# A change to a kernel

A Trainium2 kernel in raw Bass. Each change is traced through the code before it is run; then its result is given, and at the end why.

## The inputs

From the reference program:

~~~python
kernel_name = 'mk_cond_resid_d2_seqx_r8_1a7272'
~~~

The reference program's inputs, by name, type and shape:

~~~text
x: float32 [32, 32, 256]
cond_2048: float32 [32, 256]
L1_cond_ada_w: float32 [256, 1536]
L1_cond_ada_b: float32 [1536]
L1_cond_qkv_w: float32 [256, 6144]
L1_cond_qkv_b: float32 [6144]
L1_cond_out_w: float32 [2048, 256]
L1_cond_out_b: float32 [256]
L1_cond_ffn_w1: float32 [256, 1024]
L1_cond_ffn_b1: float32 [1024]
L1_cond_ffn_w2: float32 [1024, 256]
L1_cond_ffn_b2: float32 [256]
~~~

## The kernel

This version passes the check below.

~~~python
from contextlib import ExitStack
import concourse.bass as bass
from concourse import mybir
F32 = mybir.dt.float32
F32R = mybir.dt.float32r
ALU = mybir.AluOpType
ACT = mybir.ActivationFunctionType
AX_X = mybir.AxisListType.X
P = 128
HALVES = 2
EPS = 1e-6
def cond_resid_block_kernel(nc, x, cond, ada_w, ada_b, qkv_w, qkv_b, out_w, out_b,
                            ffn_w1, ffn_b1, ffn_w2, ffn_b2, out):
    B, T, C = x.shape
    TOK = B * T
    CT = C // P
    INNER = out_w.shape[0]
    NH = INNER // P
    GH = 4
    NG = NH // GH
    NU = HALVES * NG
    HT = TOK // HALVES
    TG = HT // P
    QB = P // T
    MLP = ffn_w1.shape[1]
    MT = MLP // P
    ADA = ada_w.shape[1] // P
    SCALE = float(P) ** -0.5
    PIECE = 512
    UB = 2 * GH + TG
    assert T == 32 and HT == PIECE and GH * P == PIECE and CT == 2 and MT == 8 and NG == 4
    B_QKV, B_ADA = 0, 3 * NH
    B_V = 2 * NH
    B_OUT = B_ADA + ADA
    B_F1 = B_OUT + CT
    B_F2 = B_F1 + MT
    NBIAS = B_F2 + CT
    SHIFT1, SCALE1, GATE1, SHIFT2, SCALE2, GATE2 = range(6)
    ADA1 = 2 * CT
    CHUNKS = [(0, HT // 2), (HT // 2, HT // 2), (HT, HT)]
    NC = len(CHUNKS)
    NORMS = CHUNKS + [(0, HT), (HT, HT)]
    PE_BOTH = list(range(11, 32))
    DVE_LAGS = [list(range(11)), list(range(T))]
    DIAG_LAGS = PE_BOTH
    ND = len(DIAG_LAGS) * CT
    BY_ACT = [(d, ct) for d in range(len(DIAG_LAGS)) for ct in range(CT) if ct == 0 or d % 2]
    BY_POOL = [(d, 1) for d in range(0, len(DIAG_LAGS), 2)]
    STEPS_BEFORE = [0, CT * len(DVE_LAGS[0])]
    with ExitStack() as ctx:
        def sb(name, shape, dt=F32):
            return ctx.enter_context(nc.sbuf_tensor(name, shape, dt))
        def sem(name):
            return ctx.enter_context(nc.semaphore(name))
        x0 = sb("x0", [P, CT, TOK])
        xc = sb("xc", [P, CT, TOK])
        x1h = sb("x1h", [P, CT, TOK], F32R)
        x1l = sb("x1l", [P, CT, TOK], F32R)
        yacc = sb("yacc", [P, CT, TOK])
        raw = sb("raw", [P, 8 * PIECE])
        wh = sb("wh", [P, 8 * PIECE], F32R)
        wl = sb("wl", [P, 8 * PIECE], F32R)
        pool = sb("pool", [P, 16 * PIECE])
        pt = sb("pt", [P, GH, TG, P])
        oh = sb("oh", [P, GH, HT], F32R)
        ol = sb("ol", [P, GH, HT], F32R)
        sd = sb("sd", [P, PIECE])
        pe_ = sb("pexp", [P, PIECE])
        pn = sb("pnorm", [P, PIECE])
        ident = sb("ident", [P, P])
        ones = sb("ones", [P, P])
        rows = sb("rows", [NBIAS, P])
        crow = sb("crow", [B, C])
        bT = sb("bT", [P, NBIAS])
        condT = sb("condT", [P, CT, B])
        adaT = sb("adaT", [P, ADA, B])
        mx = sb("mx", [P, GH * TG])
        sm = sb("sm", [P, GH * TG])
        rc = sb("rc", [P, GH * TG])
        ve = sb("ve", [P, TG])
        rs = sb("rs", [P, TG])
        mhalf = sb("mhalf", [P, TG])
        vt = sb("vt", [P, TG, T])
        with nc.sbuf_tensor("diag", [P, ND, P], F32) as diag, \
                nc.sbuf_tensor("adaw", [P, CT, ada_w.shape[1]], F32) as adaw:
            pass
        hh = sb("hh", [P, MT, HT], F32R)
        hl = sb("hl", [P, MT, HT], F32R)
        q_sb = pool[:, 0:2048].rearrange("p (h t) -> p h t", h=GH)
        k_sb = pool[:, 2048:4096].rearrange("p (h t) -> p h t", h=GH)
        v_sb = pool[:, 4096:6144].rearrange("p (g n) -> p g n", g=TG)
        xtok = pool[:, 6144:8192].rearrange("p (n c) -> p n c", c=C)
        hf = q_sb
        sq2 = k_sb
        otok = v_sb
        banks = [ctx.enter_context(nc.psum_tensor(f"bank{i}", [P, 512], F32)) for i in range(8)]
        PB, S_BANK, OB, YB = banks[0:3], banks[3], banks[4:6], banks[6:8]
        s_x = [sem(f"x_chunk{n}_loaded") for n in range(NC)]
        s_row = [sem("cond_loaded"), sem("biases_loaded")]
        s_adaw = [sem("adaw_first_loaded"), sem("adaw_rest_loaded")]
        s_raw = [sem(f"raw_{n}_loaded") for n in ("q", "k", "v", "o")]
        s_const, s_id0, s_zero = sem("constants_set"), sem("ident_zeroed"), sem("pt_zeroed")
        s_condt, s_cond = sem("cond_transposed"), sem("cond_copied")
        s_bt, s_btc = sem("biases_transposed"), sem("biases_copied")
        s_xt = sem("x_transposed")
        s_xe = [sem("x_copied_v"), sem("x_copied_a"), sem("x_half1_copied")]
        s_diag = [sem("diagonals_by_scalar"), sem("diagonals_by_gpsimd")]
        s_cpe, s_cdve = sem("conv_pe_done"), sem("conv_dve_steps")
        s_adap, s_adat = sem("ada_product"), sem("ada_steps")
        s_in, s_mean, s_xm, s_sq = sem("ln_input"), sem("ln_mean"), sem("ln_centred"), sem("ln_squares")
        s_var, s_ve, s_rs, s_rb = sem("ln_var"), sem("ln_var_eps"), sem("ln_rstd"), sem("ln_rstd_spread")
        s_vt = sem("ln_var_transposed")
        s_sc, s_mod, s_x1f = sem("ln_scaled"), sem("ln_normed"), sem("x1_full")
        s_hi, s_lo = sem("x1_high"), sem("x1_low")
        s_whi = [sem(f"{n}_weights_high") for n in ("q", "k", "v", "o")]
        s_wlo = [sem(f"{n}_weights_low") for n in ("q", "k", "v", "o")]
        s_proj, s_ev = sem("projections"), sem("projections_copied")
        s_s, s_mx, s_sd, s_e = sem("scores"), sem("score_max"), sem("scores_less_max"), sem("exps")
        s_sum, s_rc, s_pn, s_pt = sem("exp_sums"), sem("sum_recips"), sem("probs"), sem("probs_transposed")
        s_pv, s_ohi, s_olo = sem("attn_out"), sem("attn_out_high"), sem("attn_out_low")
        s_y = sem("out_proj")
        s_res, s_xs, s_gt = sem("residual_gated"), sem("residuals_summed"), sem("ffn_gated")
        s_f1, s_hf, s_hhi = sem("ffn_hidden"), sem("gelu_done"), sem("hidden_high")
        s_hlo = (sem("hidden_low_even"), sem("hidden_low_odd"))
        s_f2, s_fin, s_ft = sem("ffn_out"), sem("result_ready"), sem("result_transposed")
        s_fe = (sem("result_copied_v"), sem("result_copied_a"))
        s_out = sem("stored")
        def part(t, ct, span):
            return t[:, ct, span[0]:span[0] + span[1]]
        def half(t, ct, n):
            return part(t, ct, (n * HT, HT))
        def by_batch(ap):
            return ap.rearrange("p (b t) -> p b t", t=T)
        def ada(chunk, ct, span):
            b0, nb = span[0] // T, span[1] // T
            return adaT[:, CT * chunk + ct, b0:b0 + nb].unsqueeze(2).to_broadcast([P, nb, T])
        def ln_in(n, ct):
            return part(xc if n < NC else yacc, ct, NORMS[n])
        def ln_c(n, ct):
            return part(yacc if n < NC else x0, ct, NORMS[n])
        def ln_sq(n, ct):
            if n < NC:
                return part(x0, ct, NORMS[n])
            return half(x0, ct, 1) if n == NC else sq2[:, ct, :]
        STAT_BANK = [S_BANK, OB[0], S_BANK, S_BANK, OB[0]]
        ADA_PARTS = [(0, ADA1), (ADA1, 2 * ADA1), (2 * ADA1, ADA)]
        ADA_BANKS = [PB[0][:, 0:ADA1 * B], OB[1][:, 0:ADA1 * B], OB[1][:, ADA1 * B:2 * ADA1 * B]]
        ADA_STEPS = [1, 3, 4]
        ALL, FRONT, BACK = slice(0, HT), slice(0, HT // 2), slice(HT // 2, HT)
        FFN2_PIECES = [(0, 0, YB[0][:, ALL], ALL), (0, 1, YB[1][:, ALL], ALL), (1, 0, YB[0][:, ALL], ALL),
                       (1, 1, YB[1][:, FRONT], FRONT), (1, 1, PB[0][:, FRONT], BACK)]
        x_v = x.rearrange("(n q) t c -> (q t) n c", q=QB)
        out_v = out.rearrange("(n q) t c -> (q t) n c", q=QB)
        qkv_v = qkv_w.rearrange("(k p) n -> p k n", p=P)
        block = ctx.enter_context(nc.Block())
        @block.sync
        def _(sp):
            def load_x(n):
                t0, nt = CHUNKS[n][0] // P, CHUNKS[n][1] // P
                sp.dma_start(xtok[:, t0:t0 + nt, :], x_v[:, t0:t0 + nt, :]).then_inc(s_x[n], 16)
            def load_adaw(i, c0, c1):
                sp.dma_start(adaw[:, :, c0:c1], ada_w.rearrange("(k p) n -> p k n", p=P)[:, :, c0:c1])\
                    .then_inc(s_adaw[i], 16)
            def load_qkv(U, i):
                if U:
                    sp.wait_ge(s_wlo[i], 2 * U)
                c0 = (U % NG) * PIECE + i * INNER
                sp.dma_start(raw[:, 1024 * i:1024 * (i + 1)].rearrange("p (k n) -> p k n", k=CT),
                             qkv_v[:, :, c0:c0 + PIECE]).then_inc(s_raw[i], 16)
            def load_out(U):
                if U:
                    sp.wait_ge(s_wlo[3], 2 * U)
                r0 = (U % NG) * PIECE
                sp.dma_start(raw[:, 3072:4096].rearrange("p (h n) -> p h n", h=GH),
                             out_w[r0:r0 + PIECE, :].rearrange("(h p) n -> p h n", p=P)).then_inc(s_raw[3], 16)
            load_x(0)
            load_x(1)
            load_adaw(0, 0, ADA1 * P)
            for at, src in ((B_QKV, qkv_b), (B_ADA, ada_b), (B_OUT, out_b), (B_F1, ffn_b1), (B_F2, ffn_b2)):
                n = src.shape[0] // P
                sp.dma_start(rows[at:at + n, :], src.rearrange("(n p) -> n p", p=P)).then_inc(s_row[1], 16)
            for i in range(3):
                load_qkv(0, i)
            load_x(2)
            load_out(0)
            load_adaw(1, ADA1 * P, ADA * P)
            for U in range(1, NU):
                for i in range(3):
                    load_qkv(U, i)
                load_out(U)
            w1_v = ffn_w1.rearrange("(k p) n -> p k n", p=P)
            w2_v = ffn_w2.rearrange("(k p) n -> p k n", p=P)
            for i in range(4):
                sp.wait_ge(s_wlo[i], 2 * NU)
                dst = raw[:, 1024 * i:1024 * (i + 1)]
                if i < 2:
                    sp.dma_start(dst, w1_v[:, i, :]).then_inc(s_raw[i], 16)
                else:
                    sp.dma_start(dst.rearrange("p (k n) -> p k n", k=4), w2_v[:, 4 * (i - 2):4 * (i - 1), :])\
                        .then_inc(s_raw[i], 16)
            for n in range(2 * HALVES):
                sp.wait_ge(s_fe[n % 2], n // 2 + 1)
                sp.dma_start(out_v[:, 2 * n:2 * n + 2, :],
                             otok[:, n, :].rearrange("p (m c) -> p m c", c=C)).then_inc(s_out, 16)
            sp.wait_ge(s_out, 16 * 2 * HALVES)
        @block.gpsimd
        def _(g):
            g.memset(ident[:, :], 0.0).then_inc(s_id0, 1)
            g.wait_ge(s_id0, 1)
            g.affine_select(out=ident[:, :], in_=ident[:, :], compare_op=ALU.not_equal, fill=1.0,
                            base=0, pattern=[[-1, P]], channel_multiplier=1).then_inc(s_const, 1)
            g.memset(ones[:, :], 1.0 / C).then_inc(s_const, 1)
            g.memset(mhalf[:, :], -0.5).then_inc(s_const, 1)
            g.wait_ge(s_const, 3)
            g.wait_ge(s_cond, 1)
            for d, ct in BY_POOL:
                j = DIAG_LAGS[d]
                g.tensor_scalar(diag[:, CT * d + ct, :], ident[:, :], condT[:, ct, T - 1 - j:T - j], 0.0,
                                ALU.mult, ALU.add).then_inc(s_diag[1], 1)
            def low_part(U, p):
                i, cols = p // 2, slice(PIECE * p, PIECE * (p + 1))
                g.wait_ge(s_whi[i], 2 * U + p % 2 + 1)
                g.tensor_tensor(wl[:, cols], raw[:, cols], wh[:, cols].bitcast(F32), ALU.subtract)\
                    .then_inc(s_wlo[i], 1)
            def low_parts(U, i):
                low_part(U, 2 * i)
                low_part(U, 2 * i + 1)
            def rstd(n):
                nt = NORMS[n][1] // P
                g.wait_ge(s_ve, n + 1)
                g.tensor_tensor(rs[:, 0:nt], ve[:, 0:nt], mhalf[:, 0:nt], ALU.pow).then_inc(s_rs, 1)
            g.wait_ge(s_in, CT)
            low_parts(0, 0)
            low_part(0, 2)
            rstd(0)
            low_part(0, 3)
            g.wait_ge(s_lo, CT)
            low_parts(0, 2)
            rstd(1)
            g.memset(pt[:, :, :, :], 0.0).then_inc(s_zero, 1)
            low_parts(0, 3)
            for i in range(3):
                low_parts(1, i)
            for U in range(1, NU):
                if U == 3:
                    rstd(2)
                if U == 5:
                    rstd(3)
                low_parts(U + 1, 0)
                low_parts(U + 1, 1)
                low_parts(U, 3)
                low_parts(U + 1, 2)
            def hidden_low(n, m):
                g.wait_ge(s_hhi, MT * n + m + 1)
                g.tensor_tensor(hl[:, m, :], hf[:, m % 4, :], hh[:, m, :].bitcast(F32), ALU.subtract)\
                    .then_inc(s_hlo[0], 1)
            for m in (0, 2):
                hidden_low(0, m)
            low_parts(NU, 3)
            for m in (4, 6):
                hidden_low(0, m)
            rstd(4)
            for m in (0, 2, 4, 6):
                hidden_low(1, m)
        @block.scalar
        def _(a):
            a.dma_start(crow[:, :], cond).then_inc(s_row[0], 16)
            def high_parts(U, i):
                a.wait_ge(s_raw[i], 16 * (U + 1))
                if U and i < 3:
                    a.wait_ge(s_proj, UB * (U - 1) + (4 * (i + 1) if U > 1 else 6 + 2 * (i + 1)))
                elif U:
                    a.wait_ge(s_y, CT * U)
                for p in (2 * i, 2 * i + 1):
                    cols = slice(PIECE * p, PIECE * (p + 1))
                    a.activation(wh[:, cols], raw[:, cols], ACT.Copy).then_inc(s_whi[i], 1)
            def diagonals(n0, n1):
                for d, ct in BY_ACT[n0:n1]:
                    j = DIAG_LAGS[d]
                    a.activation(diag[:, CT * d + ct, :], ident[:, :], ACT.Copy,
                                 scale=condT[:, ct, T - 1 - j:T - j]).then_inc(s_diag[0], 1)
            a.wait_ge(s_const, 3)
            a.activation(rs[:, :], mhalf[:, :], ACT.Copy)
            a.wait_ge(s_cond, 1)
            diagonals(0, 2)
            for n in range(2):
                a.wait_ge(s_xt, n + 1)
                a.activation(part(x0, 1, CHUNKS[n]), (OB, YB)[n][1][:, 0:256], ACT.Copy).then_inc(s_xe[1], 1)
            diagonals(2, len(BY_ACT))
            a.wait_ge(s_bt, 1)
            a.activation(bT[:, :], PB[2][:, 0:NBIAS], ACT.Copy).then_inc(s_btc, 1)
            for i in range(3):
                high_parts(0, i)
            def squares(n):
                for ct in range(CT):
                    a.wait_ge(s_xm, CT * n + ct + 1)
                    a.activation(ln_sq(n, ct), ln_c(n, ct), ACT.Square).then_inc(s_sq, 1)
            def x1_high(n):
                for ct in range(CT):
                    a.wait_ge(s_x1f, CT * n + ct + 1)
                    a.activation(part(x1h, ct, NORMS[n]), ln_c(n, ct), ACT.Copy).then_inc(s_hi, 1)
            def bias(U, w, h):
                row = B_QKV + NH * w + GH * (U % NG) + h
                return bT[:, row:row + 1]
            def evac(U, j):
                a.wait_ge(s_proj, UB * U + j + 1)
                src = PB[j % 3][:, :]
                if j < 2 * GH:
                    a.activation((q_sb if j < GH else k_sb)[:, j % GH, :], src, ACT.Identity,
                                 bias=bias(U, j // GH, j % GH)).then_inc(s_ev, 1)
                else:
                    a.activation(v_sb[:, j - 2 * GH, :], src, ACT.Copy).then_inc(s_ev, 1)
            def evac_chunk(j):
                chunk, i = divmod(j, 6)
                t0, nt = CHUNKS[chunk]
                a.wait_ge(s_proj, j + 1)
                if i < 4:
                    for h in range(2):
                        head = 2 * (i % 2) + h
                        m = a.activation((q_sb if i < 2 else k_sb)[:, head, t0:t0 + nt],
                                         PB[j % 3][:, nt * h:nt * (h + 1)], ACT.Identity,
                                         bias=bias(0, i // 2, head))
                    m.then_inc(s_ev, 1)
                else:
                    a.activation(v_sb[:, t0 // P + i - 4, :], PB[j % 3][:, :], ACT.Copy).then_inc(s_ev, 1)
            def exps(U):
                a.wait_ge(s_sd, U + 1)
                a.activation(pe_[:, :], sd[:, :], ACT.Exp, scale=SCALE).then_inc(s_e, 1)
            def o_high(U, h):
                a.wait_ge(s_pv, GH * U + h + 1)
                a.activation(oh[:, h, :], OB[h % 2][:, :], ACT.Identity, bias=bias(U, 2, h)).then_inc(s_ohi, 1)
            squares(0)
            squares(1)
            x1_high(0)
            for ct in range(CT):
                a.wait_ge(s_xt, 3 + ct)
                a.activation(half(x0, ct, 1), YB[ct][:, :], ACT.Copy).then_inc(s_xe[2], 1)
            evac_chunk(0)
            evac_chunk(1)
            evac_chunk(2)
            x1_high(1)
            for j in range(3, UB):
                if j == UB - 1:
                    exps(0)
                evac_chunk(j)
                if j == 6:
                    high_parts(0, 3)
                if j == 8:
                    high_parts(1, 0)
                if j == 10:
                    high_parts(1, 1)
            high_parts(1, 2)
            for U in range(1, NU):
                for j in range(4):
                    evac(U, j)
                o_high(U - 1, 0)
                o_high(U - 1, 1)
                if U == 3:
                    squares(2)
                if U == 5:
                    squares(3)
                evac(U, 4)
                o_high(U - 1, 2)
                high_parts(U + 1, 0)
                o_high(U - 1, 3)
                if U == 3:
                    x1_high(2)
                if U == 5:
                    x1_high(3)
                for j in (5, 6, 7, 8):
                    evac(U, j)
                high_parts(U + 1, 1)
                exps(U)
                evac(U, 9)
                high_parts(U, 3)
                evac(U, 10)
                evac(U, 11)
                high_parts(U + 1, 2)
            def hidden(n, m):
                a.wait_ge(s_f1, MT * n + m + 1)
                if MT * n + m >= 4:
                    a.wait_ge(s_hlo[m % 2], (MT * n + m - 4) // 2 + 1)
                a.activation(hf[:, m % 4, :], PB[m % 3][:, :], ACT.Gelu,
                             bias=bT[:, B_F1 + m:B_F1 + m + 1]).then_inc(s_hf, 1)
                a.wait_ge(s_hf, MT * n + m + 1)
                a.activation(hh[:, m, :], hf[:, m % 4, :], ACT.Copy).then_inc(s_hhi, 1)
            hidden(0, 0)
            hidden(0, 1)
            hidden(0, 2)
            o_high(NU - 1, 0)
            o_high(NU - 1, 1)
            hidden(0, 3)
            o_high(NU - 1, 2)
            o_high(NU - 1, 3)
            high_parts(NU, 3)
            hidden(0, 4)
            hidden(0, 5)
            squares(4)
            hidden(0, 6)
            hidden(0, 7)
            x1_high(4)
            for m in range(MT):
                hidden(1, m)
            for n in range(HALVES):
                a.wait_ge(s_ft, 2 * n + 2)
                a.activation(otok[:, 2 * n + 1, :], OB[1][:, :], ACT.Copy).then_inc(s_fe[1], 1)
        @block.vector
        def _(v):
            v.wait_ge(s_condt, 1)
            v.tensor_copy(condT[:, :, :], S_BANK[:, 0:CT * B].rearrange("p (k b) -> p k b", k=CT))\
                .then_inc(s_cond, 1)
            for n in range(2):
                v.wait_ge(s_xt, n + 1)
                v.tensor_copy(part(x0, 0, CHUNKS[n]), (OB, YB)[n][0][:, 0:256]).then_inc(s_xe[0], 1)
            def conv(n, i0, i1):
                for i in range(i0, i1):
                    j = DVE_LAGS[n][i]
                    for ct in range(CT):
                        xs = by_batch(half(x0, ct, n))
                        acc = by_batch(half(xc, ct, n))
                        w = condT[:, ct, T - 1 - j:T - j]
                        if i:
                            v.wait_ge(s_cdve, STEPS_BEFORE[n] + CT * (i - 1) + ct + 1)
                        m = v.scalar_tensor_tensor(out=acc[:, :, j:], in0=xs[:, :, :T - j], scalar=w,
                                                   in1=(acc if i else xs)[:, :, j:], op0=ALU.mult, op1=ALU.add)
                        if n == 1 and i == T - 1:
                            m.then_inc(s_in, 1)
                        else:
                            m.then_inc(s_cdve, 1)
            def conv_sum(n):
                v.wait_ge(s_cdve, STEPS_BEFORE[1])
                for ct in range(CT):
                    v.wait_ge(s_cpe, ct + 1)
                    acc = by_batch(part(xc, ct, CHUNKS[n]))[:, :, PE_BOTH[0]:]
                    v.tensor_tensor(acc, acc, by_batch(YB[ct][:, :])[:, 8 * n:8 * n + 8, PE_BOTH[0]:], ALU.add)\
                        .then_inc(s_in, 1)
            def centre(n):
                v.wait_ge(s_mean, n + 1)
                v.wait_ge(s_in, CT * (n + 1))
                for ct in range(CT):
                    v.tensor_tensor(ln_c(n, ct), ln_in(n, ct), STAT_BANK[n][:, 0:NORMS[n][1]], ALU.subtract)\
                        .then_inc(s_xm, 1)
            def scale_up(n):
                for ct in range(CT):
                    v.wait_ge(s_sq, CT * n + ct + 1)
                    c = by_batch(ln_c(n, ct))
                    v.tensor_tensor(c, c, ada(SCALE1 if n < NC else SCALE2, ct, NORMS[n]), ALU.mult)\
                        .then_inc(s_sc, 1)
            def var_eps(n):
                v.wait_ge(s_var, n + 1)
                if n < 2:
                    nt = NORMS[n][1] // P
                    v.tensor_scalar(ve[:, 0:nt], STAT_BANK[n][:, 0:nt], EPS, None, ALU.add).then_inc(s_ve, 1)
                else:
                    v.transpose(vt[:, :, :], STAT_BANK[n][:, 0:P].rearrange("p (k r) -> p k r", r=T))\
                        .then_inc(s_vt, 1)
                    v.wait_ge(s_vt, n - 1)
                    v.tensor_scalar(ve[:, :], vt[:, :, 0:1].rearrange("p k r -> p (k r)"), EPS, None, ALU.add)\
                        .then_inc(s_ve, 1)
            def norm(n):
                v.wait_ge(s_rb, n + 1)
                v.wait_ge(s_sc, CT * (n + 1))
                for ct in range(CT):
                    v.tensor_tensor(ln_c(n, ct), ln_c(n, ct), STAT_BANK[n][:, 0:NORMS[n][1]], ALU.mult)\
                        .then_inc(s_mod, 1)
            def shift(n):
                for ct in range(CT):
                    v.wait_ge(s_mod, CT * n + ct + 1)
                    c = by_batch(ln_c(n, ct))
                    v.tensor_tensor(c, c, ada(SHIFT1 if n < NC else SHIFT2, ct, NORMS[n]), ALU.add)\
                        .then_inc(s_x1f, 1)
            def x1_low(n):
                for ct in range(CT):
                    v.wait_ge(s_hi, CT * n + ct + 1)
                    v.tensor_tensor(part(x1l, ct, NORMS[n]), ln_c(n, ct),
                                    part(x1h, ct, NORMS[n]).bitcast(F32), ALU.subtract).then_inc(s_lo, 1)
            def modulation(i):
                (m0, m1), n = ADA_PARTS[i], ADA_PARTS[i][1] - ADA_PARTS[i][0]
                v.wait_ge(s_adap, 3 if i else 1)
                v.tensor_tensor(adaT[:, m0:m1, :], ADA_BANKS[i][:, 0:n * B].rearrange("p (m b) -> p m b", b=B),
                                bT[:, B_ADA + m0:B_ADA + m1].unsqueeze(2).to_broadcast([P, n, B]),
                                ALU.add).then_inc(s_adat, 1)
            def one_plus(i, scale):
                v.wait_ge(s_adat, ADA_STEPS[i])
                sc = adaT[:, CT * scale:CT * (scale + 1), :]
                v.tensor_scalar(sc, sc, 1.0, None, ALU.add).then_inc(s_adat, 1)
                v.wait_ge(s_adat, ADA_STEPS[i] + 1)
            def softmax_front(U):
                scores = S_BANK[:, :].rearrange("p (n k) -> p n k", k=T)
                v.wait_ge(s_s, U + 1)
                v.tensor_reduce(mx[:, :], scores, AX_X, ALU.max).then_inc(s_mx, 1)
                v.wait_ge(s_mx, U + 1)
                v.tensor_tensor(sd[:, :].rearrange("p (n k) -> p n k", k=T), scores,
                                mx[:, :].unsqueeze(2).to_broadcast([P, GH * TG, T]), ALU.subtract)\
                    .then_inc(s_sd, 1)
            def softmax_probs(U):
                e3 = pe_[:, :].rearrange("p (n k) -> p n k", k=T)
                v.wait_ge(s_e, U + 1)
                v.tensor_reduce(sm[:, :], e3, AX_X, ALU.add).then_inc(s_sum, 1)
                v.wait_ge(s_sum, U + 1)
                v.reciprocal(rc[:, :], sm[:, :]).then_inc(s_rc, 1)
                v.wait_ge(s_rc, U + 1)
                v.tensor_tensor(pn[:, :].rearrange("p (n k) -> p n k", k=T), e3,
                                rc[:, :].unsqueeze(2).to_broadcast([P, GH * TG, T]), ALU.mult)\
                    .then_inc(s_pn, 1)
            def softmax_transpose(U, heads=slice(0, GH)):
                v.wait_ge(s_pn, U + 1)
                cols = slice(heads.start * TG * T, heads.stop * TG * T)
                for b in range(QB):
                    rows_b = slice(T * b, T * (b + 1))
                    dst = pt[rows_b, heads, :, T * b:T * (b + 1)].rearrange("p h g q -> p (h g) q")
                    v.transpose(dst, pn[rows_b, cols].rearrange("p (n k) -> p n k", k=T)).then_inc(s_pt, 1)
            def o_low(U, h):
                v.wait_ge(s_ohi, GH * U + h + 1)
                row = B_V + GH * (U % NG) + h
                v.scalar_tensor_tensor(out=ol[:, h, :], in0=OB[h % 2][:, :], scalar=bT[:, row:row + 1],
                                       in1=oh[:, h, :].bitcast(F32), op0=ALU.add, op1=ALU.subtract)\
                    .then_inc(s_olo, 1)
            def residual(n):
                span = NORMS[NC + n]
                for ct in range(CT):
                    v.wait_ge(s_y, CT * (NG * (n + 1) - 1) + ct + 1)
                    y = by_batch(half(yacc, ct, n))
                    v.scalar_tensor_tensor(out=y, in0=by_batch(YB[ct][:, :]),
                                           scalar=bT[:, B_OUT + ct:B_OUT + ct + 1],
                                           in1=ada(GATE1, ct, span), op0=ALU.add, op1=ALU.mult).then_inc(s_res, 1)
                for ct in range(CT):
                    v.wait_ge(s_res, CT * n + ct + 1)
                    v.tensor_tensor(half(yacc, ct, n), half(yacc, ct, n), half(xc, ct, n), ALU.add)\
                        .then_inc(s_in, 1)
            def residual_sum(n):
                for ct in range(CT):
                    v.wait_ge(s_in, CT * (NC + n) + ct + 1)
                    v.tensor_tensor(half(xc, ct, n), half(xc, ct, n), half(yacc, ct, n), ALU.add)\
                        .then_inc(s_xs, 1)
            v.wait_ge(s_cond, 1)
            v.wait_ge(s_xe[0], 2)
            v.wait_ge(s_xe[1], 2)
            conv(0, 0, len(DVE_LAGS[0]))
            conv_sum(0)
            conv_sum(1)
            centre(0)
            v.wait_ge(s_btc, 1)
            modulation(0)
            one_plus(0, SCALE1)
            scale_up(0)
            var_eps(0)
            centre(1)
            norm(0)
            shift(0)
            x1_low(0)
            scale_up(1)
            var_eps(1)
            norm(1)
            shift(1)
            x1_low(1)
            modulation(1)
            modulation(2)
            one_plus(2, SCALE2)
            v.wait_ge(s_xe[2], CT)
            conv(1, 0, 5)
            softmax_front(0)
            softmax_probs(0)
            v.wait_ge(s_zero, 1)
            softmax_transpose(0)
            conv(1, 5, 7)
            o_low(0, 0)
            o_low(0, 1)
            conv(1, 7, 8)
            o_low(0, 2)
            conv(1, 8, 9)
            o_low(0, 3)
            conv(1, 9, 17)
            softmax_front(1)
            softmax_probs(1)
            softmax_transpose(1)
            conv(1, 17, 19)
            o_low(1, 0)
            o_low(1, 1)
            conv(1, 19, 20)
            o_low(1, 2)
            conv(1, 20, 21)
            o_low(1, 3)
            conv(1, 21, T)
            softmax_front(2)
            softmax_probs(2)
            softmax_transpose(2)
            centre(2)
            o_low(2, 0)
            o_low(2, 1)
            scale_up(2)
            var_eps(2)
            o_low(2, 2)
            o_low(2, 3)
            norm(2)
            shift(2)
            x1_low(2)
            softmax_front(3)
            softmax_probs(3)
            softmax_transpose(3)
            for h in range(GH):
                o_low(3, h)
            residual(0)
            softmax_front(4)
            softmax_probs(4)
            softmax_transpose(4)
            centre(3)
            o_low(4, 0)
            o_low(4, 1)
            scale_up(3)
            var_eps(3)
            o_low(4, 2)
            o_low(4, 3)
            norm(3)
            shift(3)
            x1_low(3)
            softmax_front(5)
            softmax_probs(5)
            softmax_transpose(5)
            for h in range(GH):
                o_low(5, h)
            residual_sum(0)
            softmax_front(6)
            softmax_probs(6)
            softmax_transpose(6)
            for h in range(GH):
                o_low(6, h)
            softmax_front(7)
            softmax_probs(7)
            softmax_transpose(7, slice(0, 2))
            softmax_transpose(7, slice(2, GH))
            def hidden_low(n, m):
                v.wait_ge(s_hhi, MT * n + m + 1)
                v.tensor_tensor(hl[:, m, :], hf[:, m % 4, :], hh[:, m, :].bitcast(F32), ALU.subtract)\
                    .then_inc(s_hlo[1], 1)
            hidden_low(0, 1)
            o_low(7, 0)
            o_low(7, 1)
            hidden_low(0, 3)
            o_low(7, 2)
            o_low(7, 3)
            residual(1)
            hidden_low(0, 5)
            centre(4)
            scale_up(4)
            hidden_low(0, 7)
            var_eps(4)
            norm(4)
            shift(4)
            x1_low(4)
            residual_sum(1)
            def gated(piece):
                n, ct, bank, toks = FFN2_PIECES[piece]
                span = (n * HT + toks.start, toks.stop - toks.start)
                dst = part(x0, ct, span)
                v.wait_ge(s_f2, piece + 1)
                v.scalar_tensor_tensor(out=by_batch(dst), in0=by_batch(bank),
                                       scalar=bT[:, B_F2 + ct:B_F2 + ct + 1],
                                       in1=ada(GATE2, ct, span), op0=ALU.add, op1=ALU.mult)\
                    .then_inc(s_gt, 1)
                v.wait_ge(s_gt, piece + 1)
                v.wait_ge(s_xs, CT * n + ct + 1)
                v.tensor_tensor(dst, dst, part(xc, ct, span), ALU.add).then_inc(s_fin, 1)
            def store_copy(n):
                v.wait_ge(s_ft, 2 * n + 1)
                v.tensor_copy(otok[:, 2 * n, :], S_BANK[:, :]).then_inc(s_fe[0], 1)
            gated(0)
            gated(1)
            for m in (1, 3, 5, 7):
                hidden_low(1, m)
            store_copy(0)
            gated(2)
            gated(3)
            gated(4)
            store_copy(1)
        @block.tensor
        def _(pe):
            pe.wait_ge(s_const, 1)
            pe.wait_ge(s_row[0], 16)
            for ct in range(CT):
                m = pe.transpose(S_BANK[:, B * ct:B * (ct + 1)], crow[:, ct * P:(ct + 1) * P], ident[0:B, 0:B])
            m.then_inc(s_condt, 1)
            for n in range(2):
                t0, nt = CHUNKS[n][0] // P, CHUNKS[n][1] // P
                pe.wait_ge(s_x[n], 16)
                for ct in range(CT):
                    for t in range(nt):
                        m = pe.transpose((OB, YB)[n][ct][:, t * P:(t + 1) * P], xtok[:, t0 + t, ct * P:(ct + 1) * P], ident[:, :])
                m.then_inc(s_xt, 1)
            def conv_both(i0, i1):
                for i in range(i0, i1):
                    j = PE_BOTH[i]
                    for ct in range(CT):
                        if (i, ct) in BY_POOL:
                            pe.wait_ge(s_diag[1], BY_POOL.index((i, ct)) + 1)
                        else:
                            pe.wait_ge(s_diag[0], BY_ACT.index((i, ct)) + 1)
                        xs = by_batch(part(x0, ct, (0, HT)))
                        m = pe.matmul(by_batch(YB[ct][:, :])[:, :, j:], diag[:, CT * i + ct, :], xs[:, :, :T - j],
                                      start=(i == 0), stop=(i == len(PE_BOTH) - 1))
                        if i == len(PE_BOTH) - 1:
                            m.then_inc(s_cpe, 1)
            def mean(n):
                pe.wait_ge(s_const, 2)
                pe.wait_ge(s_in, CT * (n + 1))
                for ct in range(CT):
                    m = pe.matmul(STAT_BANK[n][:, 0:NORMS[n][1]], ones[:, :], ln_in(n, ct),
                                  start=(ct == 0), stop=(ct == CT - 1))
                m.then_inc(s_mean, 1)
            def var(n):
                pe.wait_ge(s_sq, CT * (n + 1))
                if n < 2:
                    for t in range(NORMS[n][1] // P):
                        for ct in range(CT):
                            m = pe.matmul(STAT_BANK[n][:, t:t + 1], ln_sq(n, ct)[:, t * P:(t + 1) * P],
                                          ones[:, 0:1], start=(ct == 0), stop=(ct == CT - 1))
                else:
                    for ct in range(CT):
                        for t in range(TG):
                            m = pe.matmul(STAT_BANK[n][T * t:T * (t + 1), 0:P], ones[:, 0:T],
                                          ln_sq(n, ct)[:, t * P:(t + 1) * P], start=(ct == 0), stop=(ct == CT - 1))
                m.then_inc(s_var, 1)
            def spread(n):
                pe.wait_ge(s_rs, n + 1)
                for k in range(NORMS[n][1] // P):
                    if n < 2:
                        dst = STAT_BANK[n][:, k * P:(k + 1) * P]
                    else:
                        dst = STAT_BANK[n][:, :].rearrange("p (t k r) -> p k t r", t=TG, r=T)[:, k]
                    m = pe.matmul(dst, rs[:, k:k + 1].to_broadcast([P, P]), ident[:, :], start=True, stop=True)
                m.then_inc(s_rb, 1)
            def modulation(i):
                m0, m1 = ADA_PARTS[i]
                for c in range(m0, m1):
                    for kt in range(CT):
                        m = pe.matmul(ADA_BANKS[i][:, (c - m0) * B:(c - m0 + 1) * B],
                                      adaw[:, kt, c * P:(c + 1) * P], condT[:, kt, :],
                                      start=(kt == 0), stop=(kt == CT - 1))
                m.then_inc(s_adap, 1)
            def three(dst, w_cols, act, start, stop):
                a_hi, a_lo = act
                pe.matmul(dst, wl[:, w_cols], a_hi, start=start, stop=False)
                pe.matmul(dst, wh[:, w_cols], a_lo, start=False, stop=False)
                return pe.matmul(dst, wh[:, w_cols], a_hi, start=False, stop=stop)
            def v_tile(dst, t0):
                tk = slice(t0, t0 + P)
                for kt in range(CT):
                    wc = slice(2048 + PIECE * kt, 2048 + PIECE * (kt + 1))
                    pe.matmul(dst, x1l[:, kt, tk], wh[:, wc], start=(kt == 0), stop=False)
                    pe.matmul(dst, x1h[:, kt, tk], wl[:, wc], start=False, stop=False)
                    m = pe.matmul(dst, x1h[:, kt, tk], wh[:, wc], start=False, stop=(kt == CT - 1))
                return m
            def project(U, js):
                n = U // NG
                toks = slice(n * HT, (n + 1) * HT)
                for j in js:
                    if j % GH == 0:
                        pe.wait_ge(s_wlo[j // GH], 2 * U + 2)
                    pe.wait_ge(s_ev, UB * U + j - 2)
                    dst = PB[j % 3][:, :]
                    if j < 2 * GH:
                        for kt in range(CT):
                            c0 = 1024 * (j // GH) + PIECE * kt + P * (j % GH)
                            m = three(dst, slice(c0, c0 + P), (x1h[:, kt, toks], x1l[:, kt, toks]),
                                      kt == 0, kt == CT - 1)
                    else:
                        m = v_tile(dst, n * HT + P * (j - 2 * GH))
                    m.then_inc(s_proj, 1)
            def project_chunk(chunk, tiles):
                t0, nt = CHUNKS[chunk]
                toks = slice(t0, t0 + nt)
                for i in tiles:
                    j = 6 * chunk + i
                    if i % 2 == 0:
                        pe.wait_ge(s_wlo[i // 2], 2)
                    if j >= 3:
                        pe.wait_ge(s_ev, j - 2)
                    if i < 4:
                        for h in range(2):
                            for kt in range(CT):
                                c0 = 1024 * (i // 2) + PIECE * kt + P * (2 * (i % 2) + h)
                                m = three(PB[j % 3][:, nt * h:nt * (h + 1)], slice(c0, c0 + P),
                                          (x1h[:, kt, toks], x1l[:, kt, toks]), kt == 0, kt == CT - 1)
                    else:
                        m = v_tile(PB[j % 3][:, :], t0 + P * (i - 4))
                    m.then_inc(s_proj, 1)
            def scores(U):
                pe.wait_ge(s_ev, UB * U + (2 * GH if U else 10))
                if U:
                    pe.wait_ge(s_sd, U)
                for h in range(GH):
                    for t in range(TG):
                        for b in range(QB):
                            c = t * P + b * T
                            m = pe.matmul(S_BANK[b * T:(b + 1) * T, (h * TG + t) * T:(h * TG + t + 1) * T],
                                          q_sb[:, h, c:c + T], k_sb[:, h, c:c + T], start=True, stop=True)
                m.then_inc(s_s, 1)
            def attend(U, h):
                if h == 0:
                    pe.wait_ge(s_pt, 4 * U + 4)
                    if U == 0:
                        pe.wait_ge(s_adat, ADA_STEPS[2])
                    pe.wait_ge(s_ev, UB * (U + 1))
                if h == 2 and U == NU - 1:
                    pe.wait_ge(s_pt, 4 * U + 8)
                if GH * U + h >= 2:
                    pe.wait_ge(s_olo, GH * U + h - 1)
                for t in range(TG):
                    m = pe.matmul(OB[h % 2][:, t * P:(t + 1) * P], v_sb[:, t, h * P:(h + 1) * P],
                                  pt[:, h, t, :], start=True, stop=True)
                m.then_inc(s_pv, 1)
            def out_proj(U, h):
                g = U % NG
                pe.wait_ge(s_olo, GH * U + h + 1)
                if h == 0:
                    pe.wait_ge(s_wlo[3], 2 * U + 2)
                    if U == NG:
                        pe.wait_ge(s_res, CT)
                for ct in range(CT):
                    c0 = 3072 + C * h + P * ct
                    m = three(YB[ct][:, :], slice(c0, c0 + P), (oh[:, h, :], ol[:, h, :]),
                              g == 0 and h == 0, g == NG - 1 and h == GH - 1)
                    if h == GH - 1:
                        m.then_inc(s_y, 1)
            pe.wait_ge(s_xe[0], 2)
            pe.wait_ge(s_xe[1], 2)
            conv_both(0, 14)
            pe.wait_ge(s_row[1], 16 * 5)
            pe.transpose(PB[2][:, 0:NBIAS], rows[:, :], ident[0:NBIAS, 0:NBIAS]).then_inc(s_bt, 1)
            conv_both(14, len(PE_BOTH))
            mean(0)
            pe.wait_ge(s_adaw[0], 16)
            modulation(0)
            var(0)
            mean(1)
            spread(0)
            pe.wait_ge(s_x[2], 16)
            for ct in range(CT):
                for t in range(TG):
                    m = pe.transpose(YB[ct][:, t * P:(t + 1) * P], xtok[:, TG + t, ct * P:(ct + 1) * P], ident[:, :])
                m.then_inc(s_xt, 1)
            pe.wait_ge(s_adaw[1], 16)
            modulation(1)
            pe.wait_ge(s_lo, CT)
            pe.wait_ge(s_adat, 2)
            project_chunk(0, (0,))
            var(1)
            project_chunk(0, (1, 2))
            spread(1)
            project_chunk(0, (3, 4, 5))
            modulation(2)
            pe.wait_ge(s_lo, CT * 2)
            project_chunk(1, range(0, 5))
            scores(0)
            project_chunk(1, (5,))
            for U in range(1, NU):
                ln = {3: 2, 5: 3}.get(U)
                if U == NG:
                    pe.wait_ge(s_lo, CT * NC)
                project(U, range(0, 3))
                if ln:
                    pe.wait_ge(s_sd, U)
                    mean(ln)
                project(U, (3,))
                attend(U - 1, 0)
                attend(U - 1, 1)
                project(U, (4,))
                attend(U - 1, 2)
                if ln:
                    var(ln)
                out_proj(U - 1, 0)
                attend(U - 1, 3)
                out_proj(U - 1, 1)
                if ln:
                    spread(ln)
                out_proj(U - 1, 2)
                out_proj(U - 1, 3)
                project(U, (5, 6, 7, 8))
                if ln:
                    pe.wait_ge(s_mod, CT * (ln + 1))
                scores(U)
                project(U, (9, 10, 11))
            def ffn1(n, tiles):
                toks = slice(n * HT, (n + 1) * HT)
                for i in tiles:
                    if i == 0:
                        pe.wait_ge(s_lo, CT * (NC + n + 1))
                        pe.wait_ge(s_wlo[0], 2 * NU + 2)
                        pe.wait_ge(s_wlo[1], 2 * NU + 2)
                    if n == 0 and i < 3:
                        pe.wait_ge(s_ev, UB * NU - 2 + i)
                    else:
                        pe.wait_ge(s_hf, MT * n + i - 2)
                    for kt in range(CT):
                        c0 = MLP * kt + P * i
                        m = three(PB[i % 3][:, :], slice(c0, c0 + P), (x1h[:, kt, toks], x1l[:, kt, toks]),
                                  kt == 0, kt == CT - 1)
                    m.then_inc(s_f1, 1)
            def ffn2(piece, k):
                n, ct, bank, toks = FFN2_PIECES[piece]
                pe.wait_ge(s_hlo[k % 2], (MT * n + k) // 2 + 1)
                c0 = 2048 + C * k + P * ct
                m = three(bank, slice(c0, c0 + P), (hh[:, k, toks], hl[:, k, toks]), k == 0, k == MT - 1)
                if k == MT - 1:
                    m.then_inc(s_f2, 1)
            def result_transposes(n, pair):
                pe.wait_ge(s_fin, CT * (n + 1) + n * pair)
                bank = (S_BANK, OB[1])[pair]
                if n:
                    pe.wait_ge(s_fe[pair], n)
                for i in range(2):
                    for ct in range(CT):
                        t = 2 * pair + i
                        m = pe.transpose(bank[:, C * i + P * ct:C * i + P * (ct + 1)],
                                         half(x0, ct, n)[:, t * P:(t + 1) * P], ident[:, :])
                m.then_inc(s_ft, 1)
            last = NU - 1
            ffn1(0, (0, 1, 2))
            attend(last, 0)
            attend(last, 1)
            ffn1(0, (3,))
            attend(last, 2)
            out_proj(last, 0)
            attend(last, 3)
            for h in (1, 2, 3):
                out_proj(last, h)
            ffn1(0, (4, 5))
            mean(4)
            ffn1(0, (6, 7))
            pe.wait_ge(s_wlo[2], 2 * NU + 2)
            pe.wait_ge(s_res, CT * HALVES)
            for k in range(MT):
                if k == MT // 2:
                    pe.wait_ge(s_wlo[3], 2 * NU + 2)
                ffn2(0, k)
                ffn2(1, k)
                if k == 0:
                    var(4)
                if k == 2:
                    spread(4)
            ffn1(1, range(MT))
            result_transposes(0, 0)
            result_transposes(0, 1)
            for piece in (2, 3):
                for k in range(MT):
                    ffn2(piece, k)
            for k in range(MT):
                ffn2(4, k)
                if k == MT - 3:
                    result_transposes(1, 0)
            result_transposes(1, 1)
_INS = ['x', 'cond_2048', 'L1_cond_ada_w', 'L1_cond_ada_b', 'L1_cond_qkv_w', 'L1_cond_qkv_b', 'L1_cond_out_w',
        'L1_cond_out_b', 'L1_cond_ffn_w1', 'L1_cond_ffn_b1', 'L1_cond_ffn_w2', 'L1_cond_ffn_b2']
_OUTS = [((32, 32, 256), 'float32')]
def kernel(**inputs):
    import numpy as _np
    import concourse.bacc as _bacc
    from concourse import mybir as _mybir
    from concourse.bass_utils import run_bass_kernel_spmd as _run
    nc = _bacc.Bacc("TRN2", target_bir_lowering=False, num_devices=1)
    arrays, args = {}, []
    for name in _INS:
        a = _np.ascontiguousarray(inputs[name])
        arrays[f"in_{name}_dram"] = a
        args.append(nc.dram_tensor(f"in_{name}_dram", a.shape, _mybir.dt.from_np(a.dtype), kind="ExternalInput").ap())
    for i, (shape, dtype) in enumerate(_OUTS):
        dt = _mybir.dt.from_np(_np.dtype(dtype))
        args.append(nc.dram_tensor(f"out_{i}_dram", shape, dt, kind="ExternalOutput").ap())
    cond_resid_block_kernel(nc, *args)
    r = _run(nc, [arrays], core_ids=[0])
    got = tuple(r.results[0][f"out_{i}_dram"] for i in range(len(_OUTS)))
    return got[0]
~~~

## The check

Each version is built for the chip and then run in the instruction-level simulator with its race detector on. The run must end, and the outputs must be finite and agree with the reference within bounds. A version can fail by a data race, a semaphore race, a deadlock, NaN or inf, wrong values, a read of memory that it has not written, or a refusal by the build. The simulator fills memory that was never written with NaN and refuses most reads of bytes that still belong to an earlier tile.

## Change 1, to the kernel above

~~~diff
--- before.py
+++ after.py
@@ -737,6 +737,9 @@
                                       adaw[:, kt, c * P:(c + 1) * P], condT[:, kt, :],
                                       start=(kt == 0), stop=(kt == CT - 1))
                 m.then_inc(s_adap, 1)
+            def keep_busy(count):
+                for _ in range(count):
+                    pe.matmul(PB[2][:, :], ones[:, :], raw[:, 0:PIECE], start=True, stop=True)
             def three(dst, w_cols, act, start, stop):
                 a_hi, a_lo = act
                 pe.matmul(dst, wl[:, w_cols], a_hi, start=start, stop=False)
@@ -828,19 +831,22 @@
             pe.wait_ge(s_row[1], 16 * 5)
             pe.transpose(PB[2][:, 0:NBIAS], rows[:, :], ident[0:NBIAS, 0:NBIAS]).then_inc(s_bt, 1)
             conv_both(14, len(PE_BOTH))
+            pe.wait_ge(s_raw[0], 16)
+            pe.wait_ge(s_btc, 1)
             mean(0)
             pe.wait_ge(s_adaw[0], 16)
             modulation(0)
             var(0)
             mean(1)
+            keep_busy(1)
             spread(0)
+            keep_busy(1)
             pe.wait_ge(s_x[2], 16)
             for ct in range(CT):
                 for t in range(TG):
                     m = pe.transpose(YB[ct][:, t * P:(t + 1) * P], xtok[:, TG + t, ct * P:(ct + 1) * P], ident[:, :])
                 m.then_inc(s_xt, 1)
-            pe.wait_ge(s_adaw[1], 16)
-            modulation(1)
+            keep_busy(2)
             pe.wait_ge(s_lo, CT)
             pe.wait_ge(s_adat, 2)
             project_chunk(0, (0,))
@@ -848,6 +854,8 @@
             project_chunk(0, (1, 2))
             spread(1)
             project_chunk(0, (3, 4, 5))
+            pe.wait_ge(s_adaw[1], 16)
+            modulation(1)
             modulation(2)
             pe.wait_ge(s_lo, CT * 2)
             project_chunk(1, range(0, 5))
~~~

### Trace

1. The hunks, in diff order.
 - `keep_busy(count)` is new: fp32 matmuls on PE, stationary `ones`, moving `raw[:, 0:PIECE]` (columns 0 to 511), output all 512 columns of `PB[2]`, no semaphore.
 - PE gains `pe.wait_ge(s_raw[0], 16)` and `pe.wait_ge(s_btc, 1)` before `mean(0)`.
 - `keep_busy(1)` is added after `mean(1)`, another after `spread(0)`.
 - `keep_busy(2)` stands where `pe.wait_ge(s_adaw[1], 16)` and `modulation(1)` were, before `pe.wait_ge(s_lo, CT)`.
 - That wait and `modulation(1)` (OB[1] columns 0 to 127, `s_adap`) move to just before `modulation(2)`.

2. Operands. `ones` is [128,128] F32 and `raw` is F32; the output is 512 fp32, one 2 KiB bank, which the Trainium skill's PSUM page gives as the limit for one matmul. No new allocation exists. Both operands are legal.

3. Are `ones` and `raw` written before the first read? `mean(0)` contains `pe.wait_ge(s_const, 2)` and already reads `ones`; the first `keep_busy` also follows `mean(1)`. On its own, a count of 2 after `affine_select` covers the `ones` memset only if gpsimd increments in order, but the use of `condT`-scaled diagonals settles it: `s_cond` work on gpsimd and ACT follows `wait_ge(s_const, 3)`, and PE waited for those diagonals. For `raw`, the first q load fills columns 0 to 1023 and increments `s_raw[0]` by 16; the PE wait for 16 needs the whole increment. First reads see written data.

4. Does `PB[2]` clash? The bias transpose writes it, and ACT reads it in `a.activation(bT[:, :], PB[2][:, 0:NBIAS], ACT.Copy).then_inc(s_btc, 1)`. The new `s_btc` wait puts every `keep_busy` after that read. The next user is `project_chunk(0, (1, 2))`, tile j=2, a PE write with `start` on its first matmuls; matmuls go in program order. ACT reads it only after `s_proj` reaches 3. Closed by `s_btc`.

5. Can the new waits hang? `s_bt` is raised before `conv_both(14, ...)`; ACT's diagonals precede its wait on `s_bt` and need only `s_cond`, `s_xt` and the like, all met earlier. So `s_btc` arrives. `load_qkv(0, 0)` has no wait since `if U:` is false. No cycle.

6. The move of `modulation(1)`. `s_adap` now goes 1, 2, 3 with the last two adjacent. DVE's `v.wait_ge(s_adap, 3 if i else 1)` wants 3 for parts 1 and 2, as before. Between the old and new places PE waits `s_adat` at 2 only, made by `modulation(0)` and `one_plus(0, SCALE1)`. OB[1] is rewritten by `attend(0, 1)` after `s_adat` reaches 4. `load_adaw(1, ...)` has no wait ahead of it, and `adaw` is overwritten by `hl` only in the FFN phase, far later. The move is sound.

7. Who overwrites `raw[:, 0:512]`? SP, after its unwaited loads, runs `load_qkv(1, 0)`: `sp.wait_ge(s_wlo[i], 2 * U)`, so `s_wlo[0] >= 2`, then a DMA into `raw[:, 0:1024]`. `s_wlo[0]` gets its two increments from gpsimd `low_parts(0, 0)`, which waits `s_in >= 2` and `s_whi[0]` 1 and 2. ACT's `high_parts(0, 0)` needs `s_raw[0]` and follows the `bT` copy. Is any of that after a `keep_busy`? `s_in >= 2` comes from `conv_sum(0)`, while the first `keep_busy` stands behind `mean(1)`, which wants `s_in >= 4`. The matmuls carry no increment, and the `s_wlo[0] >= 2` that SP waits for does not tell it that they have read.

8. The reverse order, DMA complete before the reads? That would need `s_raw[0] >= 32` reaching PE; it waits only for 16. Take the second call: `spread(0)` waits `s_rs >= 1`, from `rstd(0)`, which gpsimd issues after `low_parts(0, 0)` and `low_part(0, 2)`. Hence the release of the DMA is already under way, or met, about when that call and `keep_busy(2)` read columns 0 to 511. The Trainium skill's overview says engines run in parallel and only semaphores order them, and its DMA page makes the full completion count the ordering available. Neither side is ordered.

9. Values: the dummy products in `PB[2]` are dropped, so numbers would stay right; that does not remove the unordered read and write of `raw`.

10. Weighing: the PSUM side, the moved modulation and the waits hold. The DMA refill of `raw` for unit 1 against the `keep_busy` reads is a write-after-read with no edge, present on every schedule. The forecast is a data race on `raw[:, 0:512]`.

Verdict before the run: it fails with a data race (chance of passing: 5 in 100).

### Result

The version failed with a data race.

~~~text
RaceCondition: Single-core race (core 0)
READ(raw) without proper synchronization with prior op WRITE(raw) that updates raw_q_loaded to 32, but this READ only waited on raw_q_loaded >= 16. The prior op is SDMA packets on HWDGE queue of SP (qSPDynamicHW) engines 0,1,2,3,4,5,6,7,8,9,10,11,12,13,14,15 (#14 on engine 0).
Prior Instruction I-67 :  SP DMACopy wait:S[q_weights_low]>=2 out=[dt.float32@raw_set:[[4096, 128], [512, 2], [1, 512]]] in=[dt.float32@in_L1_cond_qkv_w_dram_set+512:[[6144, 128], [786432, 2], [1, 512]]] queue=qSPDynamicHW mode=Copy oob_is_err=True cce_op=AluOpType.bypass single_packet=False ant_dge_precooked=True  update:S[raw_q_loaded]+=16
Current Instruction I-1627 :  PE Matmult out=[dt.float32@bank2_set:[[512, 128], [1, 512]]] in=[dt.float32@raw_set:[[4096, 128], [1, 512]], dt.float32@ones_set:[[128, 128], [1, 128]]] start_tensor_calc=True stop_tensor_calc=True tile_size=(128, 128) tile_position=(0, 0) 
~~~

## Why change 1 failed

Another version passed the same check. Against the failing version:

~~~diff
--- before.py
+++ after.py
@@ -739,7 +739,7 @@
                 m.then_inc(s_adap, 1)
             def keep_busy(count):
                 for _ in range(count):
-                    pe.matmul(PB[2][:, :], ones[:, :], raw[:, 0:PIECE], start=True, stop=True)
+                    pe.matmul(PB[2][:, :], ones[:, :], half(xc, 0, 0), start=True, stop=True)
             def three(dst, w_cols, act, start, stop):
                 a_hi, a_lo = act
                 pe.matmul(dst, wl[:, w_cols], a_hi, start=start, stop=False)
@@ -831,7 +831,6 @@
             pe.wait_ge(s_row[1], 16 * 5)
             pe.transpose(PB[2][:, 0:NBIAS], rows[:, :], ident[0:NBIAS, 0:NBIAS]).then_inc(s_bt, 1)
             conv_both(14, len(PE_BOTH))
-            pe.wait_ge(s_raw[0], 16)
             pe.wait_ge(s_btc, 1)
             mean(0)
             pe.wait_ge(s_adaw[0], 16)
~~~

`keep_busy` reads `raw[:, 0:PIECE]` as a matmul operand on PE, but `raw` is a reused staging buffer. SP refills columns 0 to 1023 with `load_qkv(1, 0)` (I-67), gated only by `s_wlo[0] >= 2`. That count certifies the old readers alone: gpsimd's `low_part` increments it, after `g.wait_ge(s_whi[i], ...)` has covered ACT's copy. This protected the buffer in the passing kernel. The dummy matmuls increment nothing that SP waits for.

gpsimd starts `low_parts(0, 0)` after `s_in >= 2`, while the first `keep_busy` follows `mean(1)`, which waits for 4. So the refill can be released before the reads. PE waited only for `s_raw[0] >= 16`, and the refill takes it to 32: the pair the message prints, I-67 against I-1627. Which `keep_busy` call I-1627 is, the message does not say.

The rule comes from the message: a read must be ordered after the write preceding it, and a wait for an earlier count of that write's semaphore does not do it.

The repair reads `half(xc, 0, 0)`, complete at `s_in >= 4`, already waited for in `mean(1)`. Its next writer, `residual_sum(0)`, comes behind `s_y` from later PE work. That cures the race; the `s_raw` wait then has no purpose.

On a chip the race would be real but harmless by the code: `PB[2]` is discarded and tile 2 restarts all 512 columns with `start`.

The trace in hindsight. Steps 7 and 8 decided it: the refill gated by `s_wlo[0] >= 2`, matmuls without increment, and PE waiting for 16 where 32 was needed. The message prints exactly those counts.

Step 10 names one direction only: "is a write-after-read with no edge" holds, since SP waits for nothing that the dummy matmuls signal, but the reported pair runs the other way, a READ whose prior op is the WRITE I-67; step 8 had already treated that direction.

The passing version keeps the moved `modulation(1)` and the `s_btc` wait, so the doubts of steps 4 to 6 are settled for the simulator, save that over the `s_raw` wait in step 5, which that version drops. Step 9's remark on values was not run with `raw` as the operand.

To carry over. When a change adds a reader of a staging buffer that a DMA refills, check that the refill's wait counts the new reader and that the reader is ordered against the next load, even if its result is thrown away.
